# A change to a kernel

A Trainium2 kernel in raw Bass. Each change is traced through the code before it is run; then its result is given, and at the end why.

## The inputs

From the reference program:

~~~python
kernel_name = 'mk_perceiver_d2_seqx_r8_4eccc6'
~~~

The reference program's inputs, by name, type and shape:

~~~text
x: float32 [8, 32, 256]
ctx_2048: float32 [8, 512, 256]
mask_BxS2_bk0: bool [8, 512]
L0_attn_norm_w: float32 [256]
L0_attn_norm_b: float32 [256]
L0_attn_x_proj_w: float32 [256, 256]
L0_attn_dt_proj_w: float32 [256, 128]
L0_attn_dt_proj_b: float32 [256]
L0_attn_A_log: float32 [256, 64]
L0_attn_D_param: float32 [256]
L0_attn_out_proj_w: float32 [256, 256]
L0_ffn_gate_w: float32 [256, 64]
L0_ffn_bias: float32 [64]
L0_ffn_w_gate: float32 [64, 256, 96]
L0_ffn_w_up: float32 [64, 256, 96]
L0_ffn_w_down: float32 [64, 96, 256]
L0_ffn_ws_gate: float32 [256, 96]
L0_ffn_ws_up: float32 [256, 96]
L0_ffn_ws_down: float32 [96, 256]
L1_xattn_Wq: float32 [256, 256]
L1_xattn_bq: float32 [256]
L1_xattn_Wkv: float32 [256, 512]
L1_xattn_bkv: float32 [512]
L1_xattn_Wp: float32 [256, 256]
L1_xattn_bp: float32 [256]
L1_attn_W_in: float32 [1024, 256]
L1_attn_conv_w: float32 [512, 1, 4]
L1_attn_conv_b: float32 [512]
L1_attn_W_out: float32 [256, 512]
L1_attn_W_mlp1: float32 [1024, 256]
L1_attn_W_mlp2: float32 [256, 1024]
L1_ffn_gate_weight: float32 [16, 256]
L1_ffn_w_gate: float32 [16, 256, 176]
L1_ffn_w_up: float32 [16, 256, 176]
L1_ffn_w_down: float32 [16, 176, 256]
L1_ffn_ws_gate: float32 [256, 352]
L1_ffn_ws_up: float32 [256, 352]
L1_ffn_ws_down: float32 [352, 256]
~~~

## The kernel

This version passes the check below. Parts that the changes do not touch are left out, as marked.

~~~python
import concourse.bass as bass
from concourse import mybir
from contextlib import ExitStack
F32 = mybir.dt.float32
BF16 = mybir.dt.bfloat16
F16 = mybir.dt.float16
I32 = mybir.dt.int32
ALU = mybir.AluOpType
ACT = mybir.ActivationFunctionType
AX = mybir.AxisListType
ds = bass.ds
P = 128
B, L, D = 8, 32, 256
T = B * L
TC = T // P
KC = D // P
S = 512
NK = B * S
NKC = NK // P
# ... lines 20 to 40 left out
H, HD = 16, 16
# ... lines 42 to 44 left out
class Steps:
    def __init__(self, eng, sem):
        self.eng, self.sem, self.n = eng, sem, 0
    def __call__(self, ins):
        self.n += 1
        ins.then_inc(self.sem, 1)
        self.eng.wait_ge(self.sem, self.n)
class LayerNorm:
# ... lines 53 to 61 left out
    def vector(self, dve, step, out, in_, done=None, each=None):
# ... lines 63 to 69 left out
        nc.vector.tensor_scalar(self.ve[:, :], self.mv[:, :, 1], LN_EPS, None, ALU.add).then_inc(self.var_ready, 1)
# ... lines 71 to 102 left out
    def sb(name, shape, dt=F32):
        return ctx.enter_context(nc.sbuf_tensor(name, shape, dt))
    def banks(name):
        return ctx.enter_context(nc.psum_tensor(name, [P, 8, 512], F32))
    def sem(name):
        return ctx.enter_context(nc.semaphore(name))
# ... lines 109 to 115 left out
    g["before"] = sb("before_bf16", [P, P], BF16)
# ... lines 117 to 123 left out
def xattn0_stage(nc, d, g):
    ctx, sb, banks, sem = scope(nc)
    x, ident, identb = g["x"], g["ident"], g["identb"]
    with ctx:
# ... lines 128 to 141 left out
        ps = banks("a_psum")
# ... lines 143 to 150 left out
        scores_ready = sem("a_scores_ready")
# ... lines 152 to 159 left out
        with nc.Block() as block:
# ... lines 161 to 187 left out
            def _(dve):
# ... lines 189 to 195 left out
                for t in range(TC):
                    dve.wait_ge(scores_ready, t + 1)
# ... lines 198 to 210 left out
            def _(act):
                ln.scalar(act)
                act.wait_ge(xnT_psum, 1)
                nc.scalar.activation(xnT[:, :, :], ps[:, 7, :].rearrange("p (k t) -> p k t", k=KC),
                                     ACT.Copy).then_inc(xnT_ready, 1)
# ... lines 216 to 219 left out
                for t in range(TC):
                    act.wait_ge(expT_psum, t + 1)
                    nc.scalar.activation(exT[:, t, :, :], ps[:, 2 + t, :].rearrange("p (c q) -> p c q", q=P),
                                         ACT.Copy).then_inc(expT_ready, 1)
            @block.tensor
            def _(pe):
# ... lines 226 to 229 left out
                for t in range(TC):
# ... lines 231 to 236 left out
                    last.then_inc(scores_ready, 1)
# ... lines 238 to 252 left out
def scan_stage(nc, d, g):
    ctx, sb, banks, sem = scope(nc)
# ... lines 255 to 260 left out
    with ctx:
# ... lines 262 to 283 left out
        ps = banks("b_psum")
# ... lines 285 to 334 left out
        def diagonal(eng, done, t, lo, hi):
            axes = [P, hi - lo, P]
            eng.tensor_tensor(bdiag[t][:, lo:hi, :], ident[:, :].unsqueeze(1).to_broadcast(axes),
                              bc[:, t, lo:hi].unsqueeze(2).to_broadcast(axes), ALU.mult).then_inc(done, 1)
        with nc.Block() as block:
# ... lines 340 to 371 left out
            def _(dve):
# ... lines 373 to 393 left out
                nc.vector.tensor_scalar(sp_u[:, :, :], sp_e[:, :, :], 1.0, None, ALU.add).then_inc(spu_ready, 1)
# ... lines 395 to 406 left out
                nc.vector.tensor_tensor(dtT[:, :, :], sp_z[:, :, :], sp_e[:, :, :], ALU.add).then_inc(dt_ready, 1)
# ... lines 408 to 413 left out
                def scan(c, n, m, s, more):
# ... lines 415 to 417 left out
                    nc.vector.tensor_tensor_scan(h[s][:, :], dA[s % 2][:, :], ps[:, 2 * (s % 2):2 * (s % 2) + 2, :]
                                                 .rearrange("p a b -> p (a b)"), 0.0, ALU.mult, ALU.add).then_inc(h_ready, 1)
                def pair(c, n, m, s):
                    dve.wait_ge(hc_ready, m + 1)
                    hv = h[s][:, :].rearrange("p (t n q) -> p t n q", t=TC, n=NT)
                    nc.vector.tensor_tensor(hv[:, :, 0:NT // 2], hv[:, :, 0:NT // 2], hv[:, :, NT // 2:NT],
                                            ALU.add).then_inc(pair_ready, 1)
# ... lines 425 to 444 left out
            def _(act):
# ... lines 446 to 452 left out
                for k in range(DCH):
                    astep(nc.scalar.activation(sp_l[:, k, :], ps[:, 4, k * T:(k + 1) * T], ACT.Abs,
                                               bias=cols[:, 2, k:k + 1]))
                for k in range(DCH):
                    nc.scalar.activation(sp_e[:, k, :], sp_l[:, k, :], ACT.Exp, scale=-1.0).then_inc(spe_ready, 1)
# ... lines 458 to 461 left out
                for t in range(TC):
                    with act.Fori(EDGES[3], EDGES[4]) as n:
                        nc.scalar.activation(bdiag[t][:, ds(n, 1), :], ident[:, :].unsqueeze(1), ACT.Copy,
                                             scale=bc[:, t, ds(n, 1)]).then_inc(act_diag_ready, 1)
                act.wait_ge(dt_ready, 1)
                act.wait_ge(edges_ready, 2)
                def decay(c, n, m, s, more):
# ... lines 469 to 471 left out
                    for j in range(NT):
                        nc.scalar.activation(out[:, :, j, :, 1:L], src, ACT.Exp,
                                             scale=A[:, c, ds(n * NT + j, 1)]).then_inc(dA_ready, 1)
# ... lines 475 to 597 left out
def route1_logits(nc, dve, step, r, sem_max):
    dve.wait_ge(r.logits_ready, 1)
    step(nc.vector.tensor_reduce(r.nmax[:, :], r.logits_psum, AX.X, ALU.max, negate=True))
    step(nc.vector.tensor_tensor(r.scores[:, :, :], r.logits_psum,
                                 r.nmax[:, :].unsqueeze(2).to_broadcast([P, TC, E1]), ALU.add))
    nc.vector.tensor_copy(r.logit[:, :, :], r.scores[:, :, :]).then_inc(sem_max, 1)
def route1(nc, dve, step, r, sem_exp, g):
    dve.wait_ge(sem_exp, 1)
    step(nc.vector.tensor_reduce(r.sum[:, :], r.scores[:, :, :], AX.X, ALU.add))
    step(nc.vector.reciprocal(r.sum[:, :], r.sum[:, :]))
    step(nc.vector.tensor_tensor(r.ext[:, :, 0:E1], r.scores[:, :, :],
                                 r.sum[:, :].unsqueeze(2).to_broadcast([P, TC, E1]), ALU.mult))
# ... lines 610 to 616 left out
def moe_stage(nc, d, g, moe):
    ctx, sb, banks, sem = scope(nc)
    x, ident = g["x"], g["ident"]
    nm = moe.name
# ... lines 621 to 625 left out
    with ctx:
# ... lines 627 to 634 left out
        r.scores = sb(nm + "_scores", [P, TC, experts])
# ... lines 636 to 644 left out
        if first:
            r.bias = sb(nm + "_bias", [P, E0])
# ... lines 647 to 658 left out
        ps = banks(nm + "_psum")
# ... lines 660 to 686 left out
        def half_steps(eng, body):
            rounds = moe.groups // UN
            with eng.Fori(0, rounds - 1) as i:
                for s in range(UN):
                    for t in range(TC):
                        body(i * UN + s, s, t, i * (2 * UN) + (2 + 2 * s + t), i, False)
            for s in range(UN):
                grp = (rounds - 1) * UN + s
                for t in range(TC):
                    body(grp, s, t, 2 + 2 * grp + t, rounds - 1, s == UN - 1)
        with nc.Block() as block:
            @block.sync
            def _(sp):
                sp.dma_start(gate_w[:, :, :], d[f"gate{nm}"]).then_inc(small_in, 16)
                if first:
                    sp.dma_start(r.bias[:, :], d["bias0"]).then_inc(small_in, 16)
                    for s in range(2, UN):
                        sp.dma_start(slots[s], d["w0"][s]).then_inc(g["w0_in"][s], 16)
                    with sp.Fori(0, moe.groups // UN - 1) as i:
                        for s in range(UN):
                            sp.wait_ge(down_done, i * (2 * UN) + (4 + 2 * s))
                            sp.dma_start(slots[s].unsqueeze(1), d["w0"][ds(i * UN + (UN + s), 1), :, :]
# ... lines 709 to 717 left out
            def _(dve):
# ... lines 719 to 733 left out
                def weigh(grp, s, t, q, i, end):
# ... lines 735 to 738 left out
                    wv = r.w[:, t, ds(grp * moe.per, moe.per)].unsqueeze(2).to_broadcast([P, moe.per, W // moe.per])
# ... lines 740 to 744 left out
                for t in range(TC):
                    step(nc.vector.tensor_tensor(x[:, t, :], x[:, t, :], ACC[t], ALU.add))
            @block.scalar
            def _(act):
                ln.scalar(act)
                act.wait_ge(xnT_psum, 1)
                nc.scalar.activation(xnT[:, :, :], ps[:, 6, :].rearrange("p (k t) -> p k t", k=KC),
                                     ACT.Copy).then_inc(xnT_ready, 1)
                if first:
                    act.wait_ge(r.logits_ready, 1)
                    nc.scalar.activation(r.scores[:, :, :], r.logits_psum, ACT.Sigmoid).then_inc(score_ready, 1)
                else:
                    act.preload_act_table(ACT.Exp)
                    act.wait_ge(max_ready, 1)
                    nc.scalar.activation(r.scores[:, :, :], r.logit[:, :, :], ACT.Exp).then_inc(score_ready, 1)
# ... lines 760 to 763 left out
                def copy_aT(t, q, rows):
# ... lines 765 to 767 left out
                    if full:
                        last = nc.scalar.activation(aT[t][:, 0:len(full), :], av[:, 0:len(full), :], ACT.Copy)
                    if len(full) < len(rows):
                        c, k = rows[-1]
                        last = nc.scalar.activation(aT[t][0:k, c, :], av[0:k, c, :], ACT.Copy)
# ... lines 773 to 786 left out
            def _(pe):
# ... lines 788 to 803 left out
                def turn(t, q, rows):
                    pe.wait_ge(a_ready, q + 1)
                    for c, k in rows:
                        last = nc.tensor.transpose(AT[t][0:k, c * P:(c + 1) * P], a[t][:, c * P:c * P + k], ident[:, :])
                    last.then_inc(aT_psum, 1)
# ... lines 809 to 814 left out
                def weights(grp, s):
                    if first:
                        return moe.parts(slots[s], W)
                    return [v.rearrange("p o k f -> p (o k) f") for v in (
                        g["w1"][:, ds(grp, 1), 0:KC * W].rearrange("p o (k f) -> p o k f", k=KC),
                        g["w1"][:, ds(grp, 1), KC * W:2 * KC * W].rearrange("p o (k f) -> p o k f", k=KC),
                        g["w1"][:, ds(grp, 1), 2 * KC * W:].rearrange("p o (k f) -> p o k f", k=DC))]
# ... lines 822 to 831 left out
                for t in range(TC):
                    turn(t, t, rc_shared)
# ... lines 834 to 837 left out
                if first:
                    pe.wait_ge(sel_ready, 1)
                    for t in range(TC):
                        if t:
                            nc.tensor.matmul(r.count_psum[:, t, :], g["onesb"][:, :], r.selb[:, 0, :], start=True, stop=False)
                        last = nc.tensor.matmul(r.count_psum[:, t, :], g["before"][:, :], r.selb[:, t, :],
                                                start=(t == 0), stop=True)
                    last.then_inc(count_ready, 1)
                def half(grp, s, t, q, i, end):
                    turn(t, q, rc)
# ... lines 848 to 855 left out
def layer1_memory(nc, d, g, sb, sem):
    g["v"] = sb("v", [P, NKC, D])
# ... lines 858 to 866 left out
PRODUCTS = ((0, 0), (0, 1), (0, 2), (1, 0), (1, 1), (2, 0))
QROWS = len(PRODUCTS) * HD
def quantize_queries(nc, step, src, scaled, out, rest, s, rs, absmax, qs, done):
    f3, i3, q3, r3 = (a[:, :, :].rearrange("p t (h e) -> p (t h) e", e=HD) for a in (src, scaled, out, rest))
    axes = [P, TC * H, HD]
    step(nc.vector.tensor_reduce(absmax, f3, AX.X, ALU.max, apply_absolute_value=True))
    step(nc.vector.tensor_scalar(s, absmax, 1.0 / 127.0, 1e-8, ALU.mult, ALU.max))
    step(nc.vector.reciprocal(rs, s))
    step(nc.vector.tensor_tensor(i3, f3, rs.unsqueeze(2).to_broadcast(axes), ALU.mult))
    step(nc.vector.tensor_scalar(i3, i3, ROUND, ROUND, ALU.add, ALU.subtract))
    step(nc.vector.tensor_tensor(q3, i3, s.unsqueeze(2).to_broadcast(axes), ALU.mult))
    def columns(part):
        return [qs[:, :, :, j * HD:(j + 1) * HD].rearrange("p t h e -> p (t h) e")
# ... lines 880 to 889 left out
def kv_stage(nc, d, g):
    ctx, sb, banks, sem = scope(nc)
    x, ident, identb = g["x"], g["ident"], g["identb"]
    STEPS = NKC // KPS
    KEYS = KPS * P
    with ctx:
# ... lines 896 to 919 left out
        ps = banks("k_psum")
# ... lines 921 to 944 left out
        def all_steps(eng, body):
            for s in range(2):
                body(s, s, 0, True)
            with eng.Fori(1, STEPS // 2 - 1) as i:
                for s in range(2):
                    body(i * 2 + s, s, i, True)
            for s in range(2):
                body(STEPS - 2 + s, s, STEPS // 2 - 1, False)
# ... lines 953 to 956 left out
        with nc.Block() as block:
            @block.sync
            def _(sp):
# ... lines 960 to 964 left out
                def load(m, s, i, more):
                    if more:
                        ahead = m * KEYS + 2 * KEYS
                        if not isinstance(m, int):
                            ahead = sp.snap(ahead)
                        sp.wait_ge(kv_psum, m + 1)
                        sp.dma_start(cT[s][:, :, :], d["ctxT"][:, :, ds(ahead, KEYS)]).then_inc(cT_in[s], 16)
                all_steps(sp, load)
            @block.vector
            def _(dve):
# ... lines 975 to 979 left out
                step(nc.vector.tensor_scalar(bq[:, :], bq[:, :], HD ** -0.5, None, ALU.mult))
                dve.wait_ge(q_psum, 1)
                step(nc.vector.scalar_tensor_tensor(qf[:, :, :], ps[:, 5, :].rearrange("p (t c) -> p t c", t=TC), HD ** -0.5,
                                                    bq[:, :].unsqueeze(1).to_broadcast([P, TC, D]), ALU.mult, ALU.add))
# ... lines 984 to 990 left out
                def quantize_keys(m, s, i, more):
                    step.n = m * CH + lead
                    k4 = psum_kv(s, 0).rearrange("p c (h e) -> p c h e", e=HD)
                    i3 = ki[:, :, :].rearrange("p c (h e) -> p (c h) e", e=HD)
                    i4 = ki[:, :, :].rearrange("p c (h e) -> p c h e", e=HD)
# ... lines 996 to 998 left out
                    step(nc.vector.tensor_reduce(am4, k4, AX.X, ALU.max, apply_absolute_value=True))
                    step(nc.vector.tensor_scalar(sc[:, :], am[:, :], 1.0 / 127.0, 1e-8, ALU.mult, ALU.max))
                    step(nc.vector.reciprocal(rs[:, :], sc[:, :]))
                    nc.vector.tensor_tensor(i4, k4, rs4.unsqueeze(3).to_broadcast([P, KPS, H, HD]), ALU.mult).then_inc(k_read, 1)
                    dve.wait_ge(k_read, m + 3)
                    step(nc.vector.tensor_scalar(i3, i3, ROUND, ROUND, ALU.add, ALU.subtract))
                    dve.wait_ge(rest_ready, m + 1)
                    nc.vector.tensor_tensor(kq[s][:, :, :].rearrange("p c (h e) -> p (c h) e", e=HD), i3,
                                            sc[:, :].unsqueeze(2).to_broadcast([P, KPS * H, HD]), ALU.mult).then_inc(kq_ready, 1)
                    if isinstance(m, int) and m == STEPS - 1:
# ... lines 1009 to 1020 left out
                    step(nc.vector.tensor_reduce(vstep[:, :], v[:, ds(m * KPS, KPS), :].rearrange("p c n -> p n c"), AX.X,
# ... lines 1022 to 1028 left out
            def _(pool):
# ... lines 1030 to 1036 left out
                def split(m, s, i, more):
                    if isinstance(m, int) and m == STEPS - 1:
# ... lines 1039 to 1045 left out
            def _(act):
# ... lines 1047 to 1049 left out
                nc.scalar.activation(bias_part[0][:, :], bkv[:, :], ACT.Copy).then_inc(bias_ready, 1)
                for q in range(1, K_PARTS):
                    act.wait_ge(bias_ready, 1 + 2 * q)
                    nc.scalar.activation(bias_part[q][:, :], bias_rest[q - 1][:, :], ACT.Copy).then_inc(bias_ready, 1)
                    if q == 1:
                        act.wait_ge(xnT_psum, 1)
                        nc.scalar.activation(xnT[:, :, :], ps[:, 4, :].rearrange("p (k t) -> p k t", k=KC),
                                             ACT.Copy).then_inc(xnT_ready, 1)
                act.wait_ge(bias_ready, 2 * K_PARTS)
                for q in range(K_PARTS):
                    row = slice(32 * q, 32 * q + 1)
                    nc.scalar.activation(bias_rows[row, :], bias_part[q][row, :], ACT.Copy).then_inc(bias_ready, 1)
                act.preload_act_table(ACT.Copy)
                act.sem_inc(kT_ready, 2)
                act.sem_inc(v_read, 2)
                def copy_values(m, s):
                    act.wait_ge(kv_psum, m + 1)
                    nc.scalar.activation(v[:, ds(m * KPS, KPS), :], psum_kv(s, 1), ACT.Copy).then_inc(v_read, 1)
                def copy_turned(m, s, i):
                    act.wait_ge(kT_psum, m + 3)
                    act.wait_ge(kT_stored[s], i * 16 + 16)
                    nc.scalar.activation(kT[s][:, :, :], psT[s], ACT.Copy).then_inc(kT_ready, 1)
                def store(m, s):
                    act.wait_ge(kT_ready, m + 3)
                    act.dma_start(g["kT_store"][:, :, ds(m * KEYS, KEYS)], kT[s][:, :, :]).then_inc(kT_stored[s], 16)
                def split(m, s, i, more):
                    act.wait_ge(kq_ready, m + 1)
                    act.wait_ge(kT_psum, m + 1)
                    nc.scalar.activation(parts[s][:, 0], kq[s][:, :, :], ACT.Copy).then_inc(part0_ready, 1)
                    if more or s == 0:
                        copy_values(m + 1, 1 - s)
                    before = not (isinstance(m, int) and m == 0)
                    final = isinstance(m, int) and m == STEPS - 1
                    if before and not final:
                        copy_turned(m - 1, 1 - s, i - 1 + s)
                    act.wait_ge(rest_ready, m + 3)
                    nc.scalar.activation(parts[s][:, 1], rest[s][:, :, :], ACT.Copy).then_inc(part1_ready, 1)
                    if before:
# ... lines 1088 to 1095 left out
            def _(pe):
# ... lines 1097 to 1120 left out
                def turn(m, s, i, more):
                    if more:
                        project(m + 2, s, i + 1)
                    else:
                        pe.wait_ge(k_read, STEPS + 1)
                        keep_warm(nc, g, ps[:, 0, :], 12 if s == 0 else 6)
                    pe.wait_ge(part2_ready, m + 1)
                    pe.wait_ge(kT_ready, m + 1)
                    for q in range(K_PARTS):
                        for k in range(KC):
                            for j in range(KPS):
                                last = nc.tensor.transpose(psT[s][:, q * KC + k, j * P:(j + 1) * P],
                                                           parts[s][:, q, j, k * P:(k + 1) * P], identb[:, :])
                    last.then_inc(kT_psum, 1)
# ... lines 1135 to 1137 left out
                all_steps(pe, turn)
LOG255 = 5.541263545158426
HALF_ULP_ONE = 1024.0
def xattn1_stage(nc, d, g):
    ctx, sb, banks, sem = scope(nc)
    x, ident, identb = g["x"], g["ident"], g["identb"]
    QT = 4
    QUARTER = NK // QT
    CPQ = QUARTER // P
# ... lines 1147 to 1155 stand in the diff
        spent = g["w0_early"][:, :, :].rearrange("p s f -> p (s f)")
        qs = g["qs"]
        qT = sb("d_qT", [P, H, T], BF16)
        kst = [sb(f"d_kst{s}", [QROWS, NK], BF16) for s in range(2)]
        ident16 = sb("d_ident_f16", [P, P], F16)
        nm = sb("d_nmax", [P, TC, H, QT])
        zp = sb("d_zpart", [P, TC, H, QT])
        mm = sb("d_mm", [P, TC, H])
        mb = sb("d_mm_log255", [P, TC, H])
        rz = sb("d_rz", [P, TC, H])
        dm = sb("d_dm", [P, TC, H, QT])
# ... lines 1167 to 1185 stand in the diff
        ident_ready = sem("d_ident_ready")
        qT_psum = sem("d_qT_psum")
        qTa_ready = sem("d_qTa_ready")
        qTv_ready = sem("d_qTv_ready")
        scores_ready = sem("d_scores_ready")
        nm_ready = sem("d_nm_ready")
        mm_ready = sem("d_mm_ready")
        mb_ready = sem("d_mb_ready")
        e_ready = sem("d_e_ready")
# ... lines 1195 to 1200 stand in the diff
        vall_ready = sem("d_vall_ready")
        rsv_ready = sem("d_rsv_ready")
        vhf_ready = sem("d_vhf_ready")
        vh_ready = sem("d_vh_ready")
        o_ready = sem("d_o_ready")
        dm_ready = sem("d_dm_ready")
        de_ready = sem("d_de_ready")
        o_scaled = sem("d_o_scaled")
        oT_psum = sem("d_oT_psum")
# ... lines 1210 to 1228 stand in the diff
                for s in range(2):
                    sp.wait_ge(g["kT_stored"][s], 16 * (NKC // KPS // 2 + 1))
                parts = d["kT_scratch"].rearrange("(q c) n -> q c n", q=K_PARTS)
                def load_keys(row, s):
                    for j, (_, pk) in enumerate(PRODUCTS):
                        sp.dma_start(kst[s][j * HD:(j + 1) * HD, :], parts[pk, ds(row, HD), :]).then_inc(k_in[s], 16)
                for s in range(2):
                    load_keys(s * HD, s)
# ... lines 1237 to 1252 stand in the diff
                    if m >= 2:
                        pool.wait_ge(vh_ready, m - 1)
                    nc.gpsimd.tensor_tensor(vhf[s][:, :, :], g["v"][:, :, cols],
                                            rsv[:, cols].unsqueeze(1).to_broadcast([P, NKC, HD]), ALU.mult).then_inc(vhf_ready, 1)
                def round_head(m, s):
                    scale_values(m, s)
                    for j in range(APH):
# ... lines 1260 to 1268 stand in the diff
            @block.vector
            def _(dve):
                step = Steps(dve, chain)
                nc.vector.tensor_copy(ident16[:, :], identb[:, :]).then_inc(ident_ready, 1)
                for b in (1, 3):
                    dve.wait_ge(qT_psum, b + 1)
# ... lines 1275 to 1319 stand in the diff
                dve.wait_ge(de_ready, 1)
                dve.wait_ge(e_ready, APH * H)
                step(nc.vector.tensor_tensor(zp[:, :, :, :], zp[:, :, :, :], dm[:, :, :, :], ALU.mult))
                step(nc.vector.tensor_reduce(rz[:, :, :], zp[:, :, :, :], AX.X, ALU.add))
                step(nc.vector.tensor_scalar(rz[:, :, :], rz[:, :, :], 255.0, None, ALU.mult))
                step(nc.vector.reciprocal(rz[:, :, :], rz[:, :, :]))
                dve.wait_ge(o_ready, H)
                o4 = o[:, :, :].rearrange("p t (h e) -> p t h e", e=HD)
                step(nc.vector.tensor_tensor(o4, o4, rz[:, :, :].unsqueeze(3).to_broadcast([P, TC, H, HD]), ALU.mult))
                nc.vector.tensor_tensor(o[:, :, :], o[:, :, :], sv[:, :].unsqueeze(1).to_broadcast([P, TC, D]),
                                        ALU.mult).then_inc(o_scaled, 1)
                dve.wait_ge(w_in, 32)
                step(nc.vector.tensor_tensor(x[:, :, :], x[:, :, :], bp[:, :].unsqueeze(1).to_broadcast([P, TC, D]), ALU.add))
                dve.wait_ge(out_psum, 1)
                step(nc.vector.tensor_tensor(x[:, :, :], x[:, :, :], ps[:, 1, :].rearrange("p (t c) -> p t c", t=TC), ALU.add))
            @block.scalar
            def _(act):
                act.preload_act_table(ACT.Exp)
                for b in (0, 2):
                    act.wait_ge(qT_psum, b + 1)
# ... lines 1340 to 1369 stand in the diff
                act.wait_ge(oT_psum, 1)
                nc.scalar.activation(oT[:, :, :], ps[:, 0, :].rearrange("p (k t) -> p k t", k=KC),
                                     ACT.Copy).then_inc(oT_ready, 1)
            @block.tensor
            def _(pe):
                for hd in range(H):
                    for t in range(TC):
                        q = hd * TC + t
                        last = nc.tensor.transpose(flatb[0:QROWS, q * P:(q + 1) * P], qs[:, t, hd, 0:QROWS], identb[:, :])
                    if hd % HPB == HPB - 1:
                        last.then_inc(qT_psum, 1)
# ... lines 1381 to 1433 stand in the diff
                transpose_tokens(nc, ps[:, 0, :], o, ident).then_inc(oT_psum, 1)
                keep_warm(nc, g, ps[:, 2, :], 2)
                pe.wait_ge(oT_ready, 1)
                for t in range(TC):
                    for k in range(KC):
                        last = nc.tensor.matmul(ps[:, 1, t * D:(t + 1) * D], oT[:, k, t * P:(t + 1) * P], wp[:, k, :],
                                                start=(k == 0), stop=(k == KC - 1))
                last.then_inc(out_psum, 1)
def rms_norm(nc, dve, step, out, in_, ss, root_ready, count, done):
    dve.wait_ge(root_ready, count)
    step(nc.vector.tensor_scalar(ss[:, :, 1], ss[:, :, 1], 1e-12, None, ALU.max))
    step(nc.vector.reciprocal(ss[:, :, 1], ss[:, :, 1]))
    step(nc.vector.tensor_scalar(ss[:, :, 1], ss[:, :, 1], D ** 0.5, None, ALU.mult))
    nc.vector.tensor_tensor(out[:, :, :], in_[:, :, :], ss[:, :, 1:2].to_broadcast([P, TC, D]), ALU.mult).then_inc(done, 1)
def conv_stage(nc, d, g):
    ctx, sb, banks, sem = scope(nc)
# ... lines 1450 to 1452 left out
    with ctx:
# ... lines 1454 to 1470 left out
        ps = banks("e_psum")
# ... lines 1472 to 1491 left out
        with nc.Block() as block:
# ... lines 1493 to 1500 left out
            def _(dve):
# ... lines 1502 to 1509 left out
                for c in range(EC):
                    dve.wait_ge(xz_psum, c // 2 + 1)
                    step(nc.vector.tensor_scalar(xc[:, c, :], xz(c), conv[:, c, CONV - 1:CONV], conv[:, c, CONV:CONV + 1],
                                                 ALU.mult, ALU.add))
                    acc = xc[:, c, :].rearrange("p (b l) -> p b l", l=L)
                    src = xz(c).rearrange("p (b l) -> p b l", l=L)
                    for j in range(1, CONV):
                        ins = nc.vector.scalar_tensor_tensor(acc[:, :, j:L], src[:, :, 0:L - j],
                                                             conv[:, c, CONV - 1 - j:CONV - j], acc[:, :, j:L],
                                                             ALU.mult, ALU.add)
# ... lines 1520 to 1526 left out
                for t in range(TC):
                    nc.vector.tensor_tensor(y1[:, t, :], y[:, t, :], ps[:, 4 + t, 0:D], ALU.add).then_inc(y_ready, 1)
                rms_norm(nc, dve, step, hn, y1, ss, root_ready, 2, hn_ready)
                step(nc.vector.tensor_tensor(x[:, :, :], x[:, :, :], y1[:, :, :], ALU.add))
# ... lines 1531 to 1535 left out
                step(nc.vector.tensor_tensor(x[:, :, :], x[:, :, :], ps[:, 6:8, 0:D], ALU.add))
            @block.scalar
            def _(act):
# ... lines 1539 to 1544 left out
                def copy_hT(dst, count):
                    act.wait_ge(hT_psum, count)
                    nc.scalar.activation(dst[:, :, :], ps[:, 6 + count - 1, :].rearrange("p (k t) -> p k t", k=KC),
                                         ACT.Copy).then_inc(hT_ready, 1)
# ... lines 1549 to 1602 left out
    ctx, sb, banks, sem = scope(nc)
# ... lines 1604 to 1611 left out
    ctx, sb, banks, sem = scope(nc)
# ... lines 1613 to 1625 left out
def kernel(**inputs):
# ... lines 1627 to 1634 left out
    ctxt = i["ctx_2048"].reshape(NK, D)
# ... lines 1636 to 1692 left out
    d["kT_scratch"] = nc.dram_tensor("kT_scratch", (3, D, NK), BF16).ap()
# ... lines 1694 to 1696 left out
~~~

## The check

Each version is built for the chip and then run in the instruction-level simulator with its race detector on. The run must end, and the outputs must be finite and agree with the reference within bounds. A version can fail by a data race, a semaphore race, a deadlock, NaN or inf, wrong values, a read of memory that it has not written, or a refusal by the build. The simulator fills memory that was never written with NaN and refuses most reads of bytes that still belong to an earlier tile.

## Change 1, to the kernel above

~~~diff
--- before.py
+++ after.py
@@ -1147,9 +1147,13 @@
     APH = TC * QT
     HPB = 4
     LOADED = 16 * len(PRODUCTS)
-    SLOT = (0, 1, 0, 1, 2, 0, 1, 2)
-    AV_BANK = 4
+    BY_DMA = ()
+    BY_PE = tuple(j for j in range(APH) if j // QT not in BY_DMA)
+    EVEN = tuple(j for j in BY_PE if j % 2 == 0)
+    ODD = tuple(j for j in BY_PE if j % 2 == 1)
+    RING = tuple(j for j in BY_PE if j < 2) + ("values",) + tuple(j for j in BY_PE if j >= 2)
     TURN_BANK = 6
+    UNROLL, LEAD = 6, 4
     with ctx:
         wp = sb("d_wp", [P, KC, D])
         bp = sb("d_bp", [P, D])
@@ -1167,19 +1171,19 @@
         lift = [sb(f"d_lift{t}", [P, QT]) for t in range(TC)]
         e = [sb(f"d_e{j}", [P, QUARTER])[:, :] for j in range(4)] \
             + [spent[:, j * QUARTER:(j + 1) * QUARTER] for j in range(4)]
-        r = [sb(f"d_rounded{j}", [P, QUARTER], F16) for j in range(APH)]
-        pT = [sb(f"d_probsT{s}", [P, TC, NKC, P], BF16) for s in range(2)]
+        r = [sb(f"d_rounded{t}", [P, NK], F16) for t in range(TC)]
+        pT = [sb(f"d_probsT{s}", [P, TC, NKC, P], F16) for s in range(2)]
+        unlift = sb("d_minus_1024", [P, P], F16)
         vall = sb("d_v_absmax", [P, D])
         sv = sb("d_v_scale", [P, D])
         rsv = sb("d_v_rscale", [P, D])
         vhf = [sb(f"d_vh_scaled{s}", [P, NKC, HD]) for s in range(2)]
-        vh = [sb(f"d_vh{s}", [P, NKC, HD], BF16) for s in range(2)]
+        vh = [sb(f"d_vh{s}", [P, NKC, HD], F16) for s in range(2)]
         o = sb("d_o", [P, TC, D])
         oT = sb("d_oT", [P, KC, T])
         ps = banks("d_psum")
         flat = ps[:, :, :].rearrange("p a b -> p (a b)")
         flatb = flat.bitcast(BF16)
-        turned = [ps[:, TURN_BANK + b, :].bitcast(F16) for b in range(2)]
         chain = sem("d_dve_chain")
         w_in = sem("d_w_in")
         k_in = [sem(f"d_k_in{s}") for s in range(2)]
@@ -1195,6 +1199,7 @@
         lift_ready = sem("d_lift_ready")
         r_ready = sem("d_r_ready")
         turn_psum = sem("d_turn_psum")
+        turned_in = [sem(f"d_turned_in{t}") for t in range(TC)]
         even_copied = sem("d_even_copied")
         odd_copied = sem("d_odd_copied")
         av_done = sem("d_av_done")
@@ -1210,19 +1215,27 @@
         oT_ready = sem("d_oT_ready")
         out_psum = sem("d_out_psum")
         def rounds(eng, body):
-            for m in range(2):
-                body(m, m, 0)
-            with eng.Fori(1, H // 2) as i:
-                for s in range(2):
-                    body(i * 2 + s, s, i)
+            for m in range(LEAD):
+                body(m, m, m // 2)
+            with eng.Fori(0, (H - LEAD) // UNROLL) as i:
+                for c in range(LEAD, LEAD + UNROLL):
+                    body(i * UNROLL + c, c, i * (UNROLL // 2) + c // 2)
             for m in range(H, H + 2):
-                body(m, m % 2, H // 2)
+                body(m, m, m // 2)
         def live(m, lo, hi):
             return not isinstance(m, int) or lo <= m < hi
-        def quarter(j):
-            return flat[:, SLOT[j] * QUARTER:(SLOT[j] + 1) * QUARTER]
+        def quarter(c, j):
+            slot = (c * APH + j) % 3
+            return flat[:, slot * QUARTER:(slot + 1) * QUARTER]
+        def turn_bank(c, use):
+            return TURN_BANK + (c * len(RING) + RING.index(use)) % 2
+        def turn_tile(c, j):
+            return ps[:, turn_bank(c, j), :].bitcast(F16)
         def head_cols(m, back):
             return slice((m - back) * HD, (m - back + 1) * HD) if isinstance(m, int) else ds(m * HD - back * HD, HD)
+        def tile_of(a, j):
+            t, f = j // QT, j % QT
+            return a[t][:, f * QUARTER:(f + 1) * QUARTER]
         with nc.Block() as block:
             @block.sync
             def _(sp):
@@ -1237,16 +1250,23 @@
                 for dst, name in ((wp, "wp"), (bp, "bp")):
                     sp.dma_start(dst[:], d[name]).then_inc(w_in, 16)
                 sp.dma_start(g["w_inT"][:, :, :], d["w_inT"]).then_inc(g["w_inT_in"], 16)
-                def refill(m, s):
-                    row = sp.snap(m * HD + 2 * HD)
-                    sp.wait_ge(scores_ready, m * APH + APH)
-                    load_keys(row, s)
-                with sp.Fori(0, H // 2 - 1) as i:
-                    for s in range(2):
-                        refill(i * 2 + s, s)
+                def turn_unit(m, t):
+                    sp.wait_ge(r_ready, m * APH + (t + 1) * QT)
+                    if m >= 2:
+                        sp.wait_ge(av_done, m + 1)
+                    sp.dma_start_transpose(pT[m % 2][:, t, :, :], r[t][:, :]).then_inc(turned_in[t], 16)
+                for m in range(H):
+                    if 0 in BY_DMA:
+                        turn_unit(m, 0)
+                    if m + 2 < H:
+                        sp.wait_ge(scores_ready, m * APH + APH)
+                        load_keys((m + 2) * HD, m % 2)
+                    if 1 in BY_DMA:
+                        turn_unit(m, 1)
             @block.gpsimd
             def _(pool):
                 nc.gpsimd.partition_all_reduce(vall[:, :], g["vam"][:, :], P, RMAX).then_inc(vall_ready, 1)
+                nc.gpsimd.memset(unlift[:, :], -HALF_ULP_ONE).then_inc(ident_ready, 1)
                 pool.wait_ge(rsv_ready, 1)
                 def scale_values(m, s):
                     cols = slice(m * HD, (m + 1) * HD)
@@ -1260,9 +1280,11 @@
                         t, f = j // QT, j % QT
                         pool.wait_ge(lift_ready, m * TC + (t + 1))
                         pool.wait_ge(e_ready, m * APH + (j + 1))
-                        if m >= 1:
-                            pool.wait_ge(turn_psum, m * APH + (j + 1 - APH))
-                        nc.gpsimd.tensor_scalar(r[j][:, :], e[j], lift[t][:, f:f + 1], HALF_ULP_ONE, ALU.mult,
+                        if m >= 1 and j in BY_PE:
+                            pool.wait_ge(turn_psum, (m - 1) * len(BY_PE) + BY_PE.index(j) + 1)
+                        elif m >= 1 and f == 0:
+                            pool.wait_ge(turned_in[t], m * 16)
+                        nc.gpsimd.tensor_scalar(tile_of(r, j), e[j], lift[t][:, f:f + 1], HALF_ULP_ONE, ALU.mult,
                                                 ALU.add).then_inc(r_ready, 1)
                 for m in range(H):
                     round_head(m, m % 2)
@@ -1275,45 +1297,50 @@
                     nc.vector.tensor_copy(qT[0:QROWS, b * HPB:(b + 1) * HPB, :],
                                           flatb[0:QROWS, b * HPB * T:(b + 1) * HPB * T]
                                           .rearrange("p (h t) -> p h t", h=HPB)).then_inc(qTv_ready, 1)
-                dve.wait_ge(vall_ready, 1)
-                step(nc.vector.tensor_scalar(sv[:, :], vall[:, :], 1.0 / 127.0, 1e-8, ALU.mult, ALU.max))
-                nc.vector.reciprocal(rsv[:, :], sv[:, :]).then_inc(rsv_ready, 1)
-                def search(m, j):
+                def value_scale():
+                    dve.wait_ge(vall_ready, 1)
+                    step(nc.vector.tensor_scalar(sv[:, :], vall[:, :], 1.0 / 127.0, 1e-8, ALU.mult, ALU.max))
+                    nc.vector.reciprocal(rsv[:, :], sv[:, :]).then_inc(rsv_ready, 1)
+                def search(m, c, j):
                     t, f = j // QT, j % QT
                     dve.wait_ge(scores_ready, m * APH + (j + 1))
-                    nc.vector.tensor_reduce(nm[:, t, ds(m, 1), f:f + 1], quarter(j).unsqueeze(1), AX.X, ALU.max,
+                    nc.vector.tensor_reduce(nm[:, t, ds(m, 1), f:f + 1], quarter(c, j).unsqueeze(1), AX.X, ALU.max,
                                             negate=True).then_inc(nm_ready, 1)
                     if f == QT - 1:
                         dve.wait_ge(nm_ready, m * APH + (j + 1))
                         nc.vector.tensor_reduce(mm[:, t, ds(m, 1)], nm[:, t, ds(m, 1), :], AX.X, ALU.min).then_inc(mm_ready, 1)
                         dve.wait_ge(mm_ready, m * TC + (t + 1))
                         nc.vector.tensor_scalar(mb[:, t, ds(m, 1)], mm[:, t, ds(m, 1)], LOG255, None, ALU.add).then_inc(mb_ready, 1)
-                def copy_even(m, s, j):
+                def copy_even(m, c, j):
                     t, f = j // QT, j % QT
-                    dve.wait_ge(turn_psum, m * APH + (j + 1 - APH))
+                    dve.wait_ge(turn_psum, m * len(BY_PE) + (BY_PE.index(j) + 1 - len(BY_PE)))
                     if live(m, 3, H + 2):
                         dve.wait_ge(av_done, m)
-                    nc.vector.tensor_scalar(pT[1 - s][:, t, f * CPQ:(f + 1) * CPQ, :].rearrange("p c q -> p (c q)"),
-                                            turned[j % 2], -HALF_ULP_ONE, None, ALU.add).then_inc(even_copied, 1)
-                def finish(m):
+                    nc.vector.tensor_scalar(pT[1 - c % 2][:, t, f * CPQ:(f + 1) * CPQ, :].rearrange("p c q -> p (c q)"),
+                                            turn_tile(c, j), -HALF_ULP_ONE, None, ALU.add).then_inc(even_copied, 1)
+                def finish(m, c):
                     dve.wait_ge(av_done, m + 1)
-                    nc.vector.tensor_copy(o[:, :, head_cols(m, 2)], ps[:, AV_BANK:AV_BANK + TC, 0:HD]).then_inc(o_ready, 1)
-                def round_values(m, s):
+                    nc.vector.tensor_copy(o[:, :, head_cols(m, 2)], ps[:, turn_bank(c, "values"), 0:TC * HD]
+                                          .rearrange("p (t e) -> p t e", t=TC)).then_inc(o_ready, 1)
+                def round_values(m, c):
+                    s = c % 2
                     dve.wait_ge(vhf_ready, m + 1)
                     if live(m, 2, H):
                         dve.wait_ge(av_done, m + 1)
                     nc.vector.tensor_scalar(vh[s][:, :, :], vhf[s][:, :, :], ROUND, ROUND, ALU.add, ALU.subtract)\
                       .then_inc(vh_ready, 1)
-                def vector_head(m, s, i):
+                def vector_head(m, c, i):
                     for j in range(APH):
                         if live(m, 0, H):
-                            search(m, j)
-                        if j % 2 == 0 and live(m, 1, H + 1):
-                            copy_even(m, s, j)
-                        if j == 1 and live(m, 2, H + 2):
-                            finish(m)
+                            search(m, c, j)
+                        if isinstance(m, int) and m == 0 and j == 2:
+                            value_scale()
+                        if j in EVEN and live(m, 1, H + 1):
+                            copy_even(m, c, j)
+                        if j == 2 and live(m, 2, H + 2):
+                            finish(m, c)
                         if j == 5 and live(m, 0, H):
-                            round_values(m, s)
+                            round_values(m, c)
                 rounds(dve, vector_head)
                 nc.vector.tensor_tensor(dm[:, :, :, :], mm[:, :, :].unsqueeze(3).to_broadcast([P, TC, H, QT]), nm[:, :, :, :],
                                         ALU.subtract).then_inc(dm_ready, 1)
@@ -1340,30 +1367,30 @@
                     nc.scalar.activation(qT[0:QROWS, b * HPB:(b + 1) * HPB, :],
                                          flatb[0:QROWS, b * HPB * T:(b + 1) * HPB * T]
                                          .rearrange("p (h t) -> p h t", h=HPB), ACT.Copy).then_inc(qTa_ready, 1)
-                def exps(m, j):
+                def exps(m, c, j):
                     t, f = j // QT, j % QT
                     act.wait_ge(nm_ready, m * APH + (j + 1))
                     if live(m, 1, H):
                         act.wait_ge(r_ready, m * APH + (j + 1 - APH))
-                    nc.scalar.activation(e[j].unsqueeze(1), quarter(j).unsqueeze(1), ACT.Exp, bias=nm[:, t, ds(m, 1), f],
+                    nc.scalar.activation(e[j].unsqueeze(1), quarter(c, j).unsqueeze(1), ACT.Exp, bias=nm[:, t, ds(m, 1), f],
                                          accum_out=zp[:, t, ds(m, 1), f]).then_inc(e_ready, 1)
                     if f == QT - 1:
                         act.wait_ge(mb_ready, m * TC + (t + 1))
                         nc.scalar.activation(lift[t][:, :].unsqueeze(1), nm[:, t, ds(m, 1), :], ACT.Exp, scale=-1.0,
                                              bias=mb[:, t, ds(m, 1)]).then_inc(lift_ready, 1)
-                def copy_odd(m, s, j):
+                def copy_odd(m, c, j):
                     t, f = j // QT, j % QT
-                    act.wait_ge(turn_psum, m * APH + (j + 1 - APH))
+                    act.wait_ge(turn_psum, m * len(BY_PE) + (BY_PE.index(j) + 1 - len(BY_PE)))
                     if live(m, 3, H + 2):
                         act.wait_ge(av_done, m)
-                    nc.scalar.activation(pT[1 - s][:, t, f * CPQ:(f + 1) * CPQ, :].rearrange("p c q -> p (c q)"),
-                                         turned[j % 2], ACT.Copy, bias=-HALF_ULP_ONE).then_inc(odd_copied, 1)
-                def scalar_head(m, s, i):
+                    nc.scalar.activation(pT[1 - c % 2][:, t, f * CPQ:(f + 1) * CPQ, :].rearrange("p c q -> p (c q)"),
+                                         turn_tile(c, j), ACT.Copy, bias=-HALF_ULP_ONE).then_inc(odd_copied, 1)
+                def scalar_head(m, c, i):
                     for j in range(APH):
                         if live(m, 0, H):
-                            exps(m, j)
-                        if j % 2 == 1 and live(m, 1, H + 1):
-                            copy_odd(m, s, j)
+                            exps(m, c, j)
+                        if j in ODD and live(m, 1, H + 1):
+                            copy_odd(m, c, j)
                 rounds(act, scalar_head)
                 act.wait_ge(dm_ready, 1)
                 nc.scalar.activation(dm[:, :, :, :], dm[:, :, :, :], ACT.Exp).then_inc(de_ready, 1)
@@ -1381,53 +1408,63 @@
                 pe.sem_inc(av_done, 2)
                 pe.wait_ge(qTa_ready, 2)
                 pe.wait_ge(qTv_ready, 2)
-                pe.wait_ge(ident_ready, 1)
-                def scores(m, s, i, j):
+                pe.wait_ge(ident_ready, 2)
+                def scores(m, c, i, j):
                     t, f = j // QT, j % QT
                     if j == 0:
-                        pe.wait_ge(k_in[s], i * LOADED + LOADED)
-                    if j == 4 and live(m, 2, H):
-                        pe.wait_ge(o_ready, m - 1)
-                    elif j == 4:
-                        if live(m, 1, H):
-                            pe.wait_ge(e_ready, m * APH)
+                        pe.wait_ge(k_in[c % 2], i * LOADED + LOADED)
+                    if live(m, 1, H) or j >= 3:
+                        pe.wait_ge(e_ready, m * APH + (j - 2))
+                    for b in range(QUARTER // 512):
+                        at = f * QUARTER + b * 512
+                        last = nc.tensor.matmul(quarter(c, j)[:, b * 512:(b + 1) * 512], qT[0:QROWS, ds(m, 1), t * P:(t + 1) * P],
+                                                kst[c % 2][0:QROWS, at:at + 512], start=True, stop=True)
+                    last.then_inc(scores_ready, 1)
+                def bank_free(m, use):
+                    at, back = RING.index(use) - 2, 0
+                    while at < 0:
+                        at, back = at + len(RING), back + 1
+                    before = RING[at]
+                    if before == "values":
+                        if live(m, 2 + back, H + 2):
+                            pe.wait_ge(o_ready, m - (1 + back))
+                    elif live(m, 1 + back, H + 2):
+                        copied, some = ((even_copied, EVEN), (odd_copied, ODD))[before % 2]
+                        pe.wait_ge(copied, m * len(some) + (some.index(before) + 1 - (1 + back) * len(some)))
+                def turn(m, c, j):
+                    pe.wait_ge(r_ready, m * APH + (j + 1 - APH))
+                    bank_free(m, j)
+                    for b in range(CPQ):
+                        last = nc.tensor.transpose(turn_tile(c, j)[:, b * P:(b + 1) * P], tile_of(r, j)[:, b * P:(b + 1) * P],
+                                                   ident16[:, :])
+                    last.then_inc(turn_psum, 1)
+                def values(m, c, t):
+                    out = ps[:, turn_bank(c, "values"), t * HD:(t + 1) * HD]
+                    if t == 0:
+                        bank_free(m, "values")
+                        pe.wait_ge(vh_ready, m - 1)
+                    if t in BY_DMA:
+                        pe.wait_ge(turned_in[t], m * 16 - 16)
                     else:
-                        before = {0: -2, 1: -1, 2: 1, 3: 2, 5: 3, 6: 4, 7: 5}[j]
-                        if live(m, 1, H) or before > 0:
-                            pe.wait_ge(e_ready, m * APH + before)
-                    for c in range(QUARTER // 512):
-                        at = f * QUARTER + c * 512
-                        last = nc.tensor.matmul(quarter(j)[:, c * 512:(c + 1) * 512], qT[0:QROWS, ds(m, 1), t * P:(t + 1) * P],
-                                                kst[s][0:QROWS, at:at + 512], start=True, stop=True)
-                    last.then_inc(scores_ready, 1)
-                def turn(m, j):
-                    pe.wait_ge(r_ready, m * APH + (j + 1 - APH))
-                    copied = (even_copied, odd_copied)[j % 2]
-                    if live(m, 2, H + 1) or j >= 2:
-                        pe.wait_ge(copied, m * (APH // 2) + (j // 2 - APH // 2))
-                    for c in range(CPQ):
-                        last = nc.tensor.transpose(turned[j % 2][:, c * P:(c + 1) * P], r[j][:, c * P:(c + 1) * P], ident16[:, :])
-                    last.then_inc(turn_psum, 1)
-                def values(m, s):
-                    pe.wait_ge(even_copied, m * (APH // 2) - APH // 2)
-                    pe.wait_ge(odd_copied, m * (APH // 2) - APH // 2)
-                    pe.wait_ge(vh_ready, m - 1)
-                    pe.wait_ge(e_ready, (m * APH) if live(m, 0, H) else H * APH)
-                    if not live(m, 0, H + 1):
-                        pe.wait_ge(o_ready, H - 1)
-                    for t in range(TC):
-                        for c in range(NKC):
-                            last = nc.tensor.matmul(ps[:, AV_BANK + t, 0:HD], pT[s][:, t, c, :], vh[s][:, c, :],
-                                                    start=(c == 0), stop=(c == NKC - 1))
-                    last.then_inc(av_done, 1)
-                def tensor_head(m, s, i):
+                        pe.wait_ge(even_copied, m * len(EVEN) - len(EVEN))
+                        pe.wait_ge(odd_copied, m * len(ODD) - len(ODD))
+                    for b in range(NKC):
+                        last = nc.tensor.matmul(out, pT[c % 2][:, t, b, :], vh[c % 2][:, b, :], start=(b == 0),
+                                                stop=(b == NKC - 1 and t not in BY_DMA))
+                        if t in BY_DMA:
+                            last = nc.tensor.matmul(out, unlift[:, :], vh[c % 2][:, b, :], start=False, stop=(b == NKC - 1))
+                    if t == TC - 1:
+                        last.then_inc(av_done, 1)
+                def tensor_head(m, c, i):
                     for j in range(APH):
                         if live(m, 0, H):
-                            scores(m, s, i, j)
-                        if live(m, 1, H + 1):
-                            turn(m, j)
+                            scores(m, c, i, j)
+                        if j == 2 and live(m, 2, H + 2):
+                            values(m, c, 1)
+                        if j in BY_PE and live(m, 1, H + 1):
+                            turn(m, c, j)
                         if j == 1 and live(m, 2, H + 2):
-                            values(m, s)
+                            values(m, c, 0)
                 rounds(pe, tensor_head)
                 keep_warm(nc, g, ps[:, 2, :], 3)
                 pe.wait_ge(o_scaled, 1)
~~~

### Trace

**Step 1. Hunks in order.**
- Constants: `SLOT` and `AV_BANK` go; `BY_DMA`, `BY_PE`, `EVEN`, `ODD`, `RING`, `UNROLL, LEAD` arrive.
- Buffers: `r` becomes two [P, 4096] F16, `pT` and `vh` become F16, `unlift` is new (256 bytes per partition), `turned` goes.
- Semaphores: `turned_in` is new.
- Helpers: `rounds` has four leading heads and unrolls by six; `quarter(c, j)` rotates three slots; `turn_bank` and `turn_tile` alternate banks 6 and 7.
- Sync: refills are unrolled, with an unused transpose path.
- Pool: memset of `unlift` with `ident_ready`; new waits before `r`.
- Vector: `value_scale` moves into head 0; `search`, `copy_even`, `finish`, `round_values` take `c`.
- Scalar: `exps`, `copy_odd` likewise.
- PE: `scores`, `bank_free`, `turn`, and `values` split by t.

**Step 2. Constants.** NK = 4096, QT = 4, TC = 2, so APH = 8, QUARTER = 1024, CPQ = 8, NKC = 32, H = 16. `BY_DMA` is empty, so `BY_PE` = 0..7, EVEN = (0,2,4,6), ODD = (1,3,5,7), and RING = (0, 1, "values", 2, 3, 4, 5, 6, 7), nine long. `rounds` gives m = 0..3, then two trips of c = 4..9 with m = 6i + c (4..15), then 16 and 17. Is `c` a safe stand-in for `m`? 6·8 = 48 divides by 3 and 6·9 = 54 by 2, so slots and banks agree, and `i * 3 + c // 2` equals m // 2.

**Step 3. Sync.** The refill after head m waits for `scores_ready` 8m + 8 and loads head m + 2 for m = 0..13. `k_in[c % 2]` is awaited at 96(m//2) + 96, the full count of all loads so far on that semaphore. The scores of head m − 2 already waited for the earlier load, and the next load on that semaphore waits for this head's scores, so no partial count passes.

**Step 4. Score slots.** Tile q = 8m + j uses slot q % 3, banks 0 to 5. Its last user is q − 3, whose exp makes `e_ready` q − 2; the code waits for `m * APH + (j - 2)`. Head 0, j = 3 waits for 1, head 1, j = 0 for 6, head 15, j = 7 for 125. `exps` waits for `nm_ready` at its own tile, so the search read has ended too. The query transposes in banks 0 to 3 are covered by the `qTa_ready` and `qTv_ready` waits.

**Step 5. Operands and start-up.** Probabilities up to 255 and rounded values up to 127 are exact in F16, and both matmul operands are F16. A turn tile of 1024 F16 fills exactly one 2 KiB bank. `unlift` is written but never read, since `t in BY_DMA` is false. `ident_ready` now gets one from DVE and one from Pool; the wait for 2 needs both. `value_scale` runs at head 0 after search 2, and `vall_ready` depends on nothing from DVE, so no cycle arises. The space total cannot be formed, and growth is 256 bytes.

**Step 6. Pool and buffer reuse.** Rounding tile j of head m waits for `turn_psum` 8(m−1) + j + 1, the transpose of that tile of the previous head. `copy_even` writes `pT[1 - c % 2]` after `av_done` m; `av_done` starts at 2, and loop m−1's values bring it to m. `round_values` waits for m + 1, the values of the same loop. `vh_ready` m − 1 covers head m − 2. These counts agree.

**Step 7. Values in one bank.** t = 0 and t = 1 use columns 0..15 and 16..31 of one bank. The second group's start clears the written bits of the whole bank (the Trainium skill's PSUM page), but the first group is finished and its data stays. `finish` waits for `av_done` m + 1 and reads all 32 columns.

**Step 8. Does `bank_free` protect the two banks in early loops?** In loop 1 values are absent. Tile 3 (ring place 4) looks back to "values", which is not live, so no wait is emitted, although tile 0 used that bank. Tile 2's turn waited for `odd_copied` 1. ACT made it after `exps(1, 1)`, which waited for `nm_ready` 10. DVE issues that search after `copy_even` of tile 0, and the DVE queue is strict FIFO (the Trainium skill's PSUM page), with the next operation held behind the pipe drain per the Trainium skill's VectorE page. The chain closes this read. In loop 5, tile 3 waits for `o_ready` 4, made by `finish` of loop 5.

**Step 9. A middle trip.** Loop 5, `values` t = 0: place 2 − 2 = 0, back 0, before = 0. The wait is `even_copied` 5·4 + (0 + 1 − 4) = 17. Loops 1..4 made 16 and tile 0 of loop 5 makes 17, which DVE can reach after turn 0. Tile 0 itself: place −2 wraps to 7, back 1, before = 6; wait 20 + (3 + 1 − 8) = 16, met by loop 4.

**Step 10. The last trips.** What do these waits ask when no turns are left? Turns and copies are issued under `live(m, 1, H + 1)`, loops 1..16. `even_copied` therefore ends at 16·4 = 64; `copy_even` is its only increment, and no initial `sem_inc` is printed for it. In loop 16 the values wait is 64 − 3 = 61, reachable. Loop 17 still runs `values(17, 17, 0)`, because `live(m, 2, H + 2)` holds. `bank_free(17, "values")` finds before = 0, back = 0, and `elif live(m, 1 + back, H + 2)` is `1 <= 17 < 18`, true. It waits for `even_copied` 17·4 + (0 + 1 − 4) = 65.

**Step 11. Can anything supply the 65th?** In loop 17 `vector_head` skips `copy_even`, since 17 is outside 1..16. DVE goes to `finish(17)`, waiting for `av_done` 18. That increment belongs to the very `values` call PE is stuck before. The ordinary data wait in `values`, 17·4 − 4 = 64, would have been satisfied. PE stays at 65, DVE at 18, and ACT at `dm_ready`.

**Step 12. Weighing.** The bound `H + 2` suits the values' loops but not the turns', which stop one loop earlier. No earlier race or illegal operand was found in steps 3 to 9, the closest being tile 3 of loop 1. The missing increment is independent of schedule, so the forecast is a hang of PE in the last round, before the head 15 value product.

Verdict before the run: it deadlocks (chance of passing: 3 in 100).

### Result

The version deadlocked.

~~~text
DeadlockException: Deadlock detected!
simulate(): machine quiescent with 9 timeline(s) still parked — deadlock:
  The program has branches, so an instruction said to be still to come may never run.
  Core 0: PE is stuck at I-7756 (EventSemaphore, just before kernel.py:1452): d_even_copied (Sem230) is 64 and must be >= 65. Everything found on this core that adds to it has run; DVE I-4611 (TensorScalarPtr, kernel.py:1319) is the last in program order.
  Core 0: DVE is stuck at I-4613 (TensorCopy, kernel.py:1323): d_av_done (Sem232) is 17 and must be >= 18. PE I-7823 (Matmult, kernel.py:1452) would add 1, but comes 66 instructions after I-7756, where PE is stuck.
  Core 0: ACT is stuck at I-5708 (Activation, kernel.py:1396): d_dm_ready (Sem238) is 0 and must be >= 1. DVE I-4614 (TensorTensor, kernel.py:1345) would add 1, but comes 1 instruction after I-4613, where DVE is stuck.
  Core 0: SP is stuck at I-7851 (EventSemaphore, just before kernel.py:1533): barrier_Pool_Activation_PE_DVE_SP_release (Sem97) is 0 and must be >= 1. PL I-7854 (EventSemaphore) would add 4, but comes 1 instruction after I-7853, where PL is stuck; 3 more instructions would add to it.
  Core 0: PL is stuck at I-7853 (EventSemaphore, just after kernel.py:1287): barrier_Pool_Activation_PE_DVE_SP_
~~~

## Trying a fix

Steps 10 and 11 found it: PE waits for `d_even_copied` 65 in `bank_free(17, "values")` while the count ends at 64; DVE at `d_av_done` 18 and ACT at `d_dm_ready` only follow. The tile branch needs the turns' last loop, shifted by `back`; the values branch is right.

~~~diff
--- before.py
+++ after.py
@@ -1429,5 +1429,5 @@
                         if live(m, 2 + back, H + 2):
                             pe.wait_ge(o_ready, m - (1 + back))
-                    elif live(m, 1 + back, H + 2):
+                    elif live(m, 1 + back, H + 1 + back):
                         copied, some = ((even_copied, EVEN), (odd_copied, ODD))[before % 2]
                         pe.wait_ge(copied, m * len(some) + (some.index(before) + 1 - (1 + back) * len(some)))
~~~

Loop 17 drops only the wait for 65. Its values reuse the bank of tile 6 of loop 16, whose copy is the 64th, and `values` still waits for `even_copied` 64 before its first matmul. Then `av_done` reaches 18 and `o_ready` 16. All other loops keep their waits. The remaining risk is a fault hidden behind the hang, chiefly the indirectly ordered tile 3 of loop 1, or a check on final values. Chance of passing: 88 in 100.

The patched version passed the check.

The run confirms that no other fault fails the check once the wait for 65 is gone; the patched version was not run on a chip. The patch cures the fault and gives up nothing: the impossible wait goes, while `values` still waits for 64 in loop 17. It does not mend tile 3 of loop 1, where a "values" entry that is not live still leaves no direct wait for tile 0's copy.

## Why change 1 failed

A wait may not ask for more than all increments give; the rule comes from the code's arithmetic. Before the change `values` wrote banks 4 and 5, which it shared with score slot 2 but not with the turn tiles, and in its last loop it waited for `even_copied` only through `m * (APH // 2) - APH // 2`, which the copies of loops 1 to 16 supply.

A chip would hang too, since nothing in the program adds the missing increment; that is not run.

The trace in hindsight. The forecast was right, by the right cause; steps 10 and 11 decided it. Step 11 is false in "the very `values` call PE is stuck before": PE is stuck inside the t = 0 call at j = 1, while the `av_done` increment is in the t = 1 call at j = 2. Step 8 is false in "the next operation held behind the pipe drain" as a general rule: the Trainium skill's VectorE page says that a next operation that is not held starts earlier. Its ordering of tile 3 in loop 1 thus rests on the strict FIFO order of the DVE queue, not on the pipe drain. The patched version kept that ordering and passed, with no race reported.

To carry over. When the waits for a shared ring of buffers come from a formula, compute each wait in the drain rounds and compare it with the total increments of its producer, whose own live range may end a round earlier than the consumer's.
